# A change to a kernel

A Trainium2 kernel in raw Bass. Each change is traced through the code before it is run; then its result is given, and at the end why.

## The inputs

The reference program's inputs, by name, type and shape:

~~~text
x: float32 [32, 64, 1024]
itok_B_0_15: int32 [32]
itok_B_0_2: int32 [32]
itok_B_3_7: int32 [32]
L0_cond_weights: float32 [16, 64, 64]
L1_cond_weights: float32 [16, 64, 64]
L2_cond_W: float32 [1024, 1024]
L2_cond_lora_A: float32 [5, 1024, 32]
L2_cond_lora_B_w: float32 [1024, 32]
L3_cond_weight: float32 [8, 1024, 1024]
~~~

## The kernel

This version passes the check below. Parts that the changes do not touch are left out, as marked.

~~~python
import contextlib
import functools
import itertools
import numpy as np
import concourse.bass as bass
from concourse import mybir
F32 = mybir.dt.float32
F32R = mybir.dt.float32r
I32 = mybir.dt.int32
ALU = mybir.AluOpType
ACT = mybir.ActivationFunctionType
AX = mybir.AxisListType
P = 128
B, T, D = 32, 64, 1024
NC_, NL, R, NA = 16, 5, 32, 8
KT = D // P
PAIRS = B // 2
CH = 4
CT = B * T // CH
CB = B // CH
CP = PAIRS // CH
# ... lines 22 to 27 left out
SEL = 4
RING = 12
UNIT = 2 * D
HALF = KT // 2
# ... lines 32 to 59 left out
def build(nc, xt, indices, w0t, w1, wt, lora_a, lora_b, w3t, plan_c, eye_c, out):
    at = [1152]
    def sb(name, shape, dtype, offset=None):
        size = 4 * int(np.prod(shape[1:]))
        if offset is None:
            offset = at[0]
            at[0] += (size + 31) // 32 * 32
        return nc.alloc_sbuf_tensor_at(name, shape, dtype, offset=offset)
    xT = sb("xT", [P, KT, B * T], F32)
    aT_at = at[0]
    aT = sb("aT", [P, 2, KT, CT], F32R)
    ring_at = at[0]
    ring = sb("ring", [P, RING * UNIT], F32R)
    raw = sb("raw", [P, RAW, D], F32)
    stage_at = at[0]
    stage = sb("stage", [P, 2, D], F32)
    st_at = at[0]
    st = sb("st", [P, 2, 2, P], F32R)
    eye = sb("eye", [P, P + T], F32)
    plan = sb("plan", [1, HEAD + SLOTS], I32)
    toks = sb("toks", [1, 3, B], I32)
    cells_at = at[0]
    cells = sb("cells", [B, CELLS], F32)
    leaf_b = sb("leaf_b", [P, 2 * P], F32R)
    last_mix = sb("last_mix", [P, P], F32, offset=cells_at)
    last_row = raw[:, 0, :]
    asked = sb("asked", [B, B], I32)
    mix_tab = stage[:, 0, :]
    w1_s, w0_s = stage[:, 1, 0:D // 2], stage[:, 1, D // 2:D]
    by_parity = lambda ap: ap.rearrange("p g (c e n) -> p g c e n", e=2, n=T)
# ... lines 90 to 98 stand in the diff
    low_split = sb("low_split", [P, 2, CT], F32R, offset=b_at + 4 * CT)
    assert b_at + 4 * 3 * CT <= ring_at
    tiles_of = lambda half: slice(HALF, KT) if half == 1 else slice(0, HALF)
    cols_of = lambda half: slice(D // 2, D) if half == 1 else slice(0, D // 2)
    chunk = lambda c: slice(CT * c, CT * (c + 1))
    four = lambda ap: ap.rearrange("p (k n) -> p k n", k=HALF)
    ring_f = sb("ring_f", [P, RING * UNIT], F32, offset=ring_at)
# ... lines 106 to 112 stand in the diff
    both_of = lambda q: ring[:, 2 * UNIT * q:2 * UNIT * (q + 1)].rearrange("p (t k n) -> p t k n", t=2, k=HALF)
    kw = four(raw[:, 0:2, :].rearrange("p a n -> p (a n)"))
    stg = four(raw[:, 2:4, :].rearrange("p a n -> p (a n)"))
    b_raw = raw[:, 0, :]
    b_less = raw[:, 1, 0:CT]
    leaf_b_raw = raw[:, 1, CT:CT + 2 * P]
    a_raw = raw[:, 2:4, :].rearrange("p a n -> p (a n)")[:, 0:NL * KT * R]
    w1t, w2t, keep, b11 = out_block(2, 2), out_block(2, 3), out_block(1, 3), out_block(1, 2)
    later = w2t
    kw_flat, stg_flat = (raw[:, n:n + 2, :].rearrange("p a n -> p (a n)") for n in (0, 2))
    s1_flat = ring_f[:, (2 * w_slot(4) + 1) * UNIT:(2 * w_slot(4) + 2) * UNIT]
    flat_block = lambda src, a, half: src[a:a + 1, 2 - half:3 - half].rearrange("a b p k n -> p (a b k n)")
    diagonal_of = lambda ap: ap.rearrange("p (k m n) -> p (k m) n", k=HALF, n=P)[:, 0:HALF * HALF:HALF + 1, :]
# ... lines 126 to 131 stand in the diff
    first_unit = [as_leaf_w(ring[:, D // 2 * n:D // 2 * (n + 1)]) for n in range(4)]
    a22_r = four(ring[:, UNIT:2 * UNIT])
    quarter_r = lambda o, i: a22_r[:, 2 * (i - 1):2 * i, 2 * P * (o - 1):2 * P * o]
# ... lines 135 to 142 left out
    leaf_x_raw = {"B11": block4(1, 1), "T1": block4(1, 1), "T3": block4(1, 2), "B21": block4(2, 1), "T4": block4(2, 1),
                  "B22": block4(2, 2), "T2": block4(2, 2)}
    LEAF_UNITS = {"B11": 10, "T1": 11, "B21": 6, "T3": 7, "T2": 8, "B22": 9, "T4": 2}
    x_parts = lambda u: [ring[:, UNIT * u + D * n:UNIT * u + D * (n + 1)].rearrange("p (k n) -> p k n", k=2) for n in range(2)]
    leaf_x = {name: x_parts(u) for name, u in LEAF_UNITS.items()}
    LEAF = (("L1", "A11", "B11"), ("L5", "S1", "T1"), ("L2", "A12", "B21"), ("L6", "S2", "T2"), ("L3", "S4", "B22"),
            ("L7", "S3", "T3"), ("L4", "A22", "T4"))
# ... lines 150 to 156 left out
    ps = [nc.alloc_psum_tensor(f"ps{i}", [P, 2, 512], F32) for i in range(4)]
    ps_low = ps[2]
    l2_banks = [ps[i][:, j, :] for i in (0, 1, 3) for j in range(2)]
    NB = len(l2_banks)
    LEAF_AT = 4 * HALF
    def ps_l2(phase, j, o):
        return l2_banks[(HALF * (2 * phase + j) + o) % NB]
    ps_x, ps_y, ps_z = ([l2_banks[(LEAF_AT + 2 * n + o) % NB] for o in range(2)] for n in range(3))
    def bank_free(n):
        for name, first, count in (("c11", 0, KT), ("u3", KT, KT), ("R11", LEAF_AT, 2), ("R21", LEAF_AT + 2, 2),
                                   ("R12", LEAF_AT + 4, 2), ("c12", LEAF_AT + NB, KT)):
# ... lines 168 to 177 left out
    TAIL = (slice(768, 896), slice(896, D))
    def tail_ps(p, half):
        return (acc(p)[:, 1, 0:128], acc(1 - p)[:, 1, 0:128])[half]
# ... lines 181 to 187 stand in the diff
    for j in range(2):
        events += [(name, j, o) for name in ("P6", "P7") for o in range(HALF)]
    events += [(name, 0, o) for name, _, _ in LEAF for o in range(2)]
    for j in range(2):
        events += low_events(2 + j)
# ... lines 193 to 201 stand in the diff
    in_stg = lambda name: 16 * (IN_STG.index(name) + 1)
    sem = {}
    def s(name):
        if name not in sem:
            sem[name] = nc.alloc_semaphore(name)
        return sem[name]
    def wait_l2(eng, event):
        eng.wait_ge(s("l2"), at_event[event])
# ... lines 210 to 217 left out
    def adapter_raw(t):
        return in_two(raw[:, (t + 2) % RAW, :])
    def adapter_loaded(t, n):
# ... lines 221 to 226 stand in the diff
        return eng.value_load(plan[0:1, HEAD + slot:HEAD + slot + 1], min_val=0, max_val=2 ** WORD - 1)
    def get(word, field):
        return (word >> field[0]) & (2 ** field[1] - 1)
    def batches(word):
        return [get(word, BATCH0), get(word, BATCH1)]
    def ring_place(eng, word, field):
        return nc.s_assert_within(eng.snap(get(word, field) * (HALF * UNIT)), 0, (RING - HALF) * UNIT)
    def head(eng, i, lo, hi):
        return eng.value_load(plan[0:1, i:i + 1], min_val=lo, max_val=hi)
# ... lines 236 to 238 left out
    def end_slot(eng, n_slots):
# ... lines 240 to 242 left out
        return m, half, *(eng.value_load(plan[0:1, bass.ds(m + (HEAD - back), 1)], min_val=0, max_val=2 ** WORD - 1)
                          for back in range(2))
    def within(eng, value, lo, hi):
        return nc.s_assert_within(eng.snap(value), lo, hi)
    def out_part(row, part, rows=slice(0, T)):
        return out[bass.ds(row, 1), rows, END_COLS[part]].rearrange("a t d -> (a t) d")
    with nc.Block() as block:
        @block.sync
        def _(sp):
            block_of = lambda src, a, half: src[a:a + 1, 2 - half:3 - half].rearrange("a b p k n -> p (a b k) n")
            x_block = lambda half, c: block_of(xt, c, half)
            w_block = lambda out_half, in_half: block_of(wt, 2 - out_half, in_half)
            def load_x(n, half, c):
# ... lines 256 to 261 stand in the diff
                sp.dma_start(raw_of(w_slot(w)), w_block(out_half, in_half)).then_inc(s(f"w_in{w}"), 16)
            def load_stg(half, c):
                sp.dma_start(stg, x_block(half, c)).then_inc(s("stg"), 16)
            def load_kw(src):
                sp.dma_start(kw, src).then_inc(s("kw"), 16)
            def load_keep(c):
                sp.dma_start(keep, x_block(2, c)).then_inc(s("keep"), 16)
            for k in range(HALF):
                one = slice(k, k + 1)
                sp.dma_start(raw_of(w_slot(0))[:, one, :], w_block(1, 1)[:, one, :]).then_inc(s(f"w_in0_{k}"), 16)
                if k:
                    sp.dma_start(raw_of(x_slot(0))[:, one, :], x_block(1, 0)[:, one, :]).then_inc(s(f"x_in0_{k}"), 16)
# ... lines 274 to 276 left out
            load_x(1, 1, 1)
            sp.dma_start(a_raw, lora_a).then_inc(s("stg"), 16)
            load_x(2, 2, 0)
            sp.dma_start(b_raw, lora_b).then_inc(s("kw"), 16)
# ... lines 281 to 283 left out
            def load_later(half, c):
                sp.dma_start(later, x_block(half, c)).then_inc(s("later"), 16)
# ... lines 286 to 288 left out
            load_x(3, 2, 1)
# ... lines 290 to 292 left out
            sp.dma_start(b11, x_block(1, 0)).then_inc(s("b11"), 16)
            sp.wait_ge(s("seed"), HALF)
            sp.dma_start(t4_of(0), x_block(2, 0)).then_inc(s("B21_0"), 16)
            wait_l2(sp, ("C11", 1, 3))
            sp.dma_start(a22, w_block(2, 2)).then_inc(s("a22"), 16)
            sp.wait_ge(s("x_lo"), HALF * 6)
            load_keep(3)
            sp.wait_ge(s("w_lo"), HALF * 4)
            load_later(1, 3)
            sp.wait_ge(s("T4"), 1)
# ... lines 303 to 320 stand in the diff
                    sp.wait_ge(s("w_lo"), n * KT + (t + WBASE - RAW + 1))
                    src = w3t[bass.ds(e, 1), t * P:(t + 1) * P, :].rearrange("a p (q n) -> p (a q) n", q=2)
                    sp.dma_start(adapter_raw(t), src).then_inc(s(f"raw{t % RAW}"), 16)
            def first_adapters(k, t0):
# ... lines 325 to 331 stand in the diff
                    sp.dma_start(adapter_raw(t), src).then_inc(s(f"raw{t % RAW}"), 16)
            def store(p, word, name, summed=False):
                rows, single = batches(word), get(word, SINGLE)
                with sp.If(single < 1):
                    for h in range(2):
                        if summed:
                            sp.wait_ge(s("end_sum"), h + 1)
                        sp.dma_start(out[bass.ds(rows[h], 1), :, :].rearrange("a t d -> (a t) d"),
                                     stage[h * T:(h + 1) * T, p, :]).then_inc(s(name), 16)
                with sp.Else():
                    if summed:
                        sp.wait_ge(s("end_sum"), 2)
                    for t in range(0, T, T // 2):
                        sp.dma_start(out[bass.ds(rows[0], 1), t:t + T // 2, :].rearrange("a t d -> (a t) d"),
                                     stage[t:t + T // 2, p, :]).then_inc(s(name), 16)
            def store_last(p, rows, single):
                def store_cols(h, cols, name):
                    sp.dma_start(out[bass.ds(rows[h], 1), :, cols].rearrange("a t d -> (a t) d"),
# ... lines 350 to 379 left out
            for i in range(ENDS):
                word = step(i, word)
                if i == LOOK:
                    m, _, end_word, ahead = end_slot(sp, n_slots)
# ... lines 384 to 388 left out
            def last(p):
# ... lines 390 to 398 left out
        def _(pool):
            pool.wait_ge(s("eye"), 16)
            as_f32 = lambda ap: ap.bitcast(F32)
# ... lines 402 to 407 left out
            def slot_lo(i, word, tiles=(0, KT)):
# ... lines 409 to 411 left out
                for h in range(2):
                    pool.wait_ge(s("s_hi"), before_it + h + 1)
                    pool.tensor_tensor(x3_split(i, ks, P + h * T, T), xT[:, ks, bass.ds(which[h] * T, T)],
                                       as_f32(x3_split(i, ks, h * T, T)), ALU.subtract).then_inc(s("s_lo"), 1)
            def mixers(i, word):
# ... lines 417 to 421 left out
                for h, b in enumerate(batches(word)):
# ... lines 423 to 426 left out
                    pool.tensor_copy(st[:, i % 2, h, 0:T], as_f32(tab[:, bass.ds(c, 1), 0:T])).then_inc(s("st"), 1)
                    pool.wait_ge(s("st"), 4 * i + 2 * h + 1)
                    pool.tensor_copy(st[own, i % 2, h, T:P], as_f32(tab[own, bass.ds(c, 1), T:P])).then_inc(s("st"), 1)
# ... lines 430 to 451 left out
            pool.wait_ge(s("stg"), in_stg("B11_0"))
            pool.dma_start(stg_flat, flat_block(xt, 2, 1), accum_op=ALU.add).then_inc(s("T1"), 16)
            pool.wait_ge(s("w_in4"), 16)
            pool.dma_start(s1_flat, kw_flat, accum_op=ALU.add).then_inc(s("S1_sum"), 16)
            pool.wait_ge(s("S1_sum"), 16)
            pool.dma_start(kw_flat, flat_block(wt, 1, 2), accum_op=ALU.add).then_inc(s("S4"), 16)
            v = diagonal_of(s1_flat)
# ... lines 459 to 466 stand in the diff
            adapter_eyes(0, 0)
            word = slot_word(pool, 0)
            slot_lo(0, word, (0, HALF))
# ... lines 470 to 472 left out
            def step(i, earlier, word):
# ... lines 474 to 479 left out
                for w in ([], [earlier, word])[i] if i < 2 else [word]:
                    with pool.If(get(w, LOAD_A) > 0):
                        adapter_eyes(HALF, pool.snap(get(w, THIS)))
                    with pool.If(get(w, MORE) > 0):
                        adapter_eyes(0, pool.snap(get(w, THIS) + 1))
# ... lines 485 to 496 left out
        def _(act):
            act.dma_start(raw_of(x_slot(0))[:, 0, :], xt[0, 1, :, 0, :]).then_inc(s("x_in0_0"), 16)
            act.dma_start(eye[:, :], eye_c).then_inc(s("eye"), 16)
            act.dma_start(toks[:, :, :], indices).then_inc(s("toks"), 16)
            act.dma_start(asked[:, :], indices[:, 2, :].to_broadcast([B, B])).then_inc(s("consts"), 16)
            act.dma_start(cells[:, 0:C_SIZE], plan_c).then_inc(s("consts"), 16)
            as_f32 = lambda ap: ap.bitcast(F32)
            def w_hi(w, src, ks=slice(0, HALF)):
                act.activation(hi_of(w_slot(w))[:, ks, :], src[:, ks, :], ACT.Copy).then_inc(s("w_hi"), ks.stop - ks.start)
            def x_hi(n, src, ks=slice(0, HALF)):
                act.activation(hi_of(x_slot(n))[:, ks, :], src[:, ks, :], ACT.Copy).then_inc(s("x_hi"), ks.stop - ks.start)
            halves = (slice(0, 2), slice(2, HALF))
            def w_loaded(w):
                act.wait_ge(s(f"w_in{w}"), 16)
                for ks in halves:
                    w_hi(w, raw_of(w_slot(w)), ks)
            def x_loaded(n):
                act.wait_ge(s(f"x_in{n}"), 16)
                for ks in halves:
                    x_hi(n, raw_of(x_slot(n)), ks)
            def x_from(n, src, name, value):
                act.wait_ge(s(name), value)
                if src is not None:
# ... lines 520 to 529 stand in the diff
                    l = act.value_load(toks[0:1, 1, b:b + 1], min_val=0, max_val=NL - 1)
# ... lines 531 to 536 stand in the diff
            def low_cols(c):
                wait_l2(act, ("low", c, CP - 1))
                act.activation(low[:, :].rearrange("p (j n) -> p j n", n=P), low_parts_of(1), ACT.Copy).then_inc(s("low_cols"), 1)
# ... lines 540 to 547 stand in the diff
            def copy_out(event, phase, j, dst, name, os=range(HALF)):
                for o in os:
                    wait_l2(act, (event, j, o))
                    act.activation(dst[:, o, :], ps_l2(phase, j, o), ACT.Copy).then_inc(s(name), 1)
# ... lines 552 to 555 left out
            def seed(j, os):
                for o in os:
                    act.wait_ge(s("t1"), HALF * j + o + 1)
                    act.wait_ge(*bank_free(nth_bank(1, j, o)))
                    act.activation(ps_l2(1, j, o), out_block(2, j)[:, o, :], ACT.Copy).then_inc(s("seed"), 1)
            def leaf_w_hi(name):
                act.activation(leaf_w[name][0], leaf_w_raw(name), ACT.Copy).then_inc(s("leaf_w_hi"), 1)
# ... lines 563 to 565 left out
            def leaf_x_hi(name, before, sum_of=None):
# ... lines 567 to 571 left out
                act.activation(leaf_x[name][0], leaf_x_raw[name], ACT.Copy).then_inc(s("leaf_x_hi"), 1)
            def leaf_seed():
                for o in range(2):
                    wait_l2(act, ("L1", 0, o))
                    act.wait_ge(*bank_free(LEAF_AT + 2 + o))
                    act.activation(ps_y[o], ps_x[o], ACT.Copy).then_inc(s("leaf_seed"), 1)
            def leaf_out(event, src, dst, name):
                for o in range(2):
                    wait_l2(act, (event, 0, o))
                    act.activation(dst[:, o, :], src[o], ACT.Copy).then_inc(s(name), 1)
            def w_from(w, src, name, value):
                act.wait_ge(s(name), value)
# ... lines 584 to 589 left out
            act.activation(hi_of(w_slot(0))[:, 0, P:], raw_of(w_slot(0))[:, 0, P:], ACT.Copy).then_inc(s("w_hi_off"), 1)
            act.wait_ge(s("A11"), 1)
            act.activation(hi_of(w_slot(0))[:, 0, 0:P], raw_of(w_slot(0))[:, 0, 0:P], ACT.Copy).then_inc(s("w_hi"), 1)
# ... lines 593 to 600 left out
            act.wait_ge(s("stg"), in_stg("a"))
            act.activation(a_tab[:, :, :, 0, :].rearrange("p l k r -> p (l k) r"),
                           a_raw.rearrange("p (a r) -> p a r", r=R), ACT.Copy).then_inc(s("a_tab"), 1)
            x_loaded(2)
            act.wait_ge(s("mm"), 2)
            for e in range(2):
                rows = slice(T * e, T * (e + 1))
                act.activation(mix_tab_of(rows, e), by_parity(ps_low[rows, :, :])[:, :, :, e, :], ACT.Copy).then_inc(s("mix_tab"), 1)
            act.wait_ge(s("kw"), 16)
            act.activation(b_split[:, :], b_raw, ACT.Copy, scale=0.5).then_inc(s("b_split"), 1)
# ... lines 611 to 614 left out
            act.activation(b_diff[:, :], b_less, ACT.Copy, scale=0.5).then_inc(s("b_split"), 1)
            act.wait_ge(s("leaf_b"), 1)
            act.activation(leaf_b[:, :], leaf_b_raw, ACT.Copy, scale=0.5).then_inc(s("leaf_b"), 1)
            low_highs(0)
            act.wait_ge(s("a_tab"), 2)
            act.wait_ge(s("toks"), 16)
# ... lines 621 to 639 left out
            wait_l2(act, ("low", 1, 3))
# ... lines 641 to 654 left out
            x_from(7, keep, "T3", 2)
            u3(0, (3,))
            leaf_x_hi("B11", x_last[5])
            act.wait_ge(s("x_lo"), HALF * 8)
            u2(1, first_two)
            leaf_x_hi("T1", x_last[5], "T1")
            u2(1, last_two)
            leaf_x_hi("B21", x_last[6])
            leaf_x_hi("T3", x_last[6], "T3")
            act.wait_ge(s("T4"), 2)
            u3(1)
            leaf_x_hi("B22", x_last[7])
            leaf_seed()
            leaf_x_hi("T2", x_last[7], "T2")
            act.wait_ge(s("leaf_x"), in_leaf_x("lo T2"))
            leaf_out("L5", ps_z, out_block(2, 1)[:, 2:4, :], "R22")
            leaf_x_hi("T4", w_last[3], "T4")
# ... lines 672 to 690 stand in the diff
            wait_l2(act, ("C22", 1, 1))
            for t in range(HALF):
                adapter_hi(t, in_two(unit(KT + t, 0)), 0)
            def slot_hi(i, word, tiles=(0, KT)):
# ... lines 695 to 698 left out
                for h in range(2):
                    act.activation(x3_split(i, ks, h * T, T), xT[:, ks, bass.ds(which[h] * T, T)], ACT.Copy).then_inc(s("s_hi"), 1)
            def rows_hi(p):
                for h in range(2):
                    own = slice(h * T, (h + 1) * T)
                    act.activation(r_tile(h)[own, :], acc(p)[own, :, :].rearrange("p a n -> p (a n)"), ACT.Copy)\
                       .then_inc(s("r_hi"), 1)
            def mixed_cols(p, word):
                single = get(word, SINGLE)
# ... lines 708 to 728 left out
            act.activation(tab[:, :, 0:T], mix_tab.rearrange("p (c n) -> p c n", n=T), ACT.Copy).then_inc(s("tab_hi"), 1)
# ... lines 730 to 757 left out
            def last_rows(p, part):
                act.wait_ge(s("end_left"), part + 1)
                act.activation(last_row[:, END_COLS[part]], end_acc(p, part), ACT.Copy).then_inc(s("end_rows"), 1)
            def last(p):
# ... lines 762 to 773 left out
                act.activation(stage[:, p, END_COLS[1]], end_ps(p, 1), ACT.Copy).then_inc(s("end_out2"), 1)
                act.wait_ge(s("tail_mixed"), 2)
                act.activation(stage[:, p, TAIL[1]], tail_ps(p, 1), ACT.Copy).then_inc(s("end_out2"), 1)
# ... lines 777 to 797 left out
        def _(dve):
            as_f32 = lambda ap: ap.bitcast(F32)
            dve.wait_ge(s("x_in0_0"), 16)
            dve.tensor_copy(hi_of(x_slot(0))[:, 0, :], raw_of(x_slot(0))[:, 0, :]).then_inc(s("x_hi"), 1)
# ... lines 802 to 818 left out
            def x_lo(n, src=None, ks=slice(0, HALF)):
# ... lines 820 to 822 left out
                dve.tensor_tensor(lo_of(q)[:, ks, :], src[:, ks, :], as_f32(hi_of(q)[:, ks, :]), ALU.subtract)\
                   .then_inc(s("x_lo"), ks.stop - ks.start)
            halves = (slice(0, 2), slice(2, HALF))
# ... lines 826 to 828 left out
            def x_los(n, src=None):
                for ks in halves:
                    x_lo(n, src, ks)
            def t3(j):
                dve.wait_ge(s("keep"), 16 * (j + 1))
                if j == 0:
                    dve.wait_ge(s("stg"), in_stg("B12_0"))
                else:
                    dve.wait_ge(s("later"), 16)
                dve.tensor_tensor(keep, keep, later if j else stg, ALU.add).then_inc(s("T3"), 1)
            def t2(j):
# ... lines 840 to 842 left out
                else:
                    dve.wait_ge(s("stg"), in_stg("B11_1"))
                dve.tensor_tensor(stg, stg if j else b11, keep, ALU.add).then_inc(s("T2"), 1)
            def t4(j):
# ... lines 847 to 852 left out
                dve.tensor_tensor(t4_of(j), later if j else t4_of(0), stg, ALU.add).then_inc(s("T4"), 1)
            def leaf_w_sum(name, a, b, op):
                dve.tensor_tensor(leaf_w_raw(name), a, b, op).then_inc(s("leaf_w"), 1)
            def leaf_w_lo(name):
                dve.wait_ge(s("leaf_w_hi"), in_w_hi(name))
                hi, lo = leaf_w[name]
                dve.tensor_tensor(lo, leaf_w_raw(name), as_f32(hi), ALU.subtract).then_inc(s("leaf_w"), 1)
# ... lines 860 to 878 left out
            def leaf_x_lo(name):
                dve.wait_ge(s("leaf_x_hi"), in_x_hi(name))
                hi, lo = leaf_x[name]
                dve.tensor_tensor(lo, leaf_x_raw[name], as_f32(hi), ALU.subtract).then_inc(s("leaf_x"), 1)
            def leaf_add(event, src, other, dst, name, after=None):
                for o in range(2):
                    if after is not None:
                        dve.wait_ge(s(after[0]), after[1] + o)
                    if event is not None:
                        wait_l2(dve, (event, 0, o))
                    dve.tensor_tensor(dst[:, o, :], src[o], other[:, o, :], ALU.add).then_inc(s(name), 1)
            def tiles2(ap):
                return [ap[:, o, :] for o in range(2)]
            def s2():
                dve.wait_ge(s("w1t"), 16)
                dve.wait_ge(s("w2t"), 16)
                dve.wait_ge(s("kw"), 32)
                dve.tensor_tensor(kw, w1t, kw, ALU.subtract).then_inc(s("S2"), 1)
                dve.wait_ge(s("S2"), 1)
                dve.tensor_tensor(kw, kw, w2t, ALU.subtract).then_inc(s("S2"), 1)
            def s3():
                dve.wait_ge(s("S2"), 2)
                dve.tensor_tensor(w2t, w2t, w1t, ALU.subtract).then_inc(s("S3"), 1)
            def add_out(event, phase, j, src, dst, name, os=range(HALF)):
                for o in os:
                    wait_l2(dve, (event, j, o))
                    dve.tensor_tensor(dst[:, o, :], ps_l2(phase, j, o), src[:, o, :], ALU.subtract).then_inc(s(name), 1)
            c22 = lambda j: add_out("C22", 2, j, out_block(2, j + 2), out_block(2, j + 2), "c22")
            c12 = lambda j: add_out("C12", 2, j, out_block(1, j + 2), out_block(1, j + 2), "c12")
            def low_sum(c):
                v = low[:, :].rearrange("p (j n) -> p j n", n=P)
                dve.wait_ge(s("low_cols"), c + 1)
                dve.tensor_tensor(v, low_parts_of(0), v, ALU.add).then_inc(s("low_sum"), 1)
            def low_lows(c):
                for h, src in ((0, 0), (1, 2)):
                    dve.wait_ge(s("low_hi"), 5 * c + h + 1)
# ... lines 915 to 920 stand in the diff
            def plan_steps():
                used, done = [C_SIZE], [0]
                def cell(*shape):
# ... lines 924 to 974 left out
                first, order, last = cell(NA), cell(NA), cell(NA)
# ... lines 976 to 1062 left out
            def take(n=None):
                for _ in itertools.islice(making, n):
                    pass
# ... lines 1066 to 1072 left out
            for k in range(HALF):
# ... lines 1074 to 1080 left out
                if k == 2:
                    dve.wait_ge(s("toks"), 16)
# ... lines 1083 to 1087 left out
            dve.tensor_tensor(a_tab[:, :, :, 1, :].rearrange("p l k r -> p (l k) r"), a_raw.rearrange("p (a r) -> p a r", r=R),
                              as_f32(a_tab[:, :, :, 0, :].rearrange("p l k r -> p (l k) r")), ALU.subtract).then_inc(s("a_tab"), 1)
            x_los(2)
            dve.wait_ge(s("a_tab"), 2)
            for b, l in enumerate(loras):
                dve.tensor_copy(a_sel[:, b // 2, :, b % 2, :, :].rearrange("p k t r -> p k (t r)"),
                                as_f32(a_tab[:, bass.ds(l, 1), :, :, :].rearrange("p l k t r -> p (l k) (t r)")))\
                   .then_inc(s("a_sel0"), 1)
            w_los(1, raw_of(w_slot(1)))
            dve.wait_ge(s("kw"), 16)
            dve.tensor_tensor(b_less, b_raw[:, cols_of(1)], b_raw[:, cols_of(2)], ALU.subtract).then_inc(s("b_less"), 1)
            dve.tensor_tensor(leaf_b_raw, b_raw[:, 0:2 * P], b_raw[:, 2 * P:4 * P], ALU.subtract).then_inc(s("leaf_b"), 1)
# ... lines 1100 to 1102 left out
            for n, (v, src) in enumerate(((b_split, b_raw), (b_diff, b_less))):
                if n:
                    dve.wait_ge(s("b_split"), 3)
                dve.scalar_tensor_tensor(v[3 * R:, :], src[3 * R:, :], 0.5, as_f32(v[3 * R:, :]),
                                         ALU.mult, ALU.subtract).then_inc(s("b_split"), 1)
            low_lows(0)
            dve.wait_ge(s("leaf_b"), 2)
            dve.scalar_tensor_tensor(leaf_b[3 * R:, :], leaf_b_raw[3 * R:, :], 0.5, as_f32(leaf_b[3 * R:, :]),
                                     ALU.mult, ALU.subtract).then_inc(s("leaf_b"), 1)
# ... lines 1112 to 1137 left out
            leaf_x_sum("T1", block4(1, 2), block4(1, 1), ALU.subtract, "lo B11")
            leaf_x_sum("T3", block4(2, 2), block4(1, 2), ALU.subtract, "T1")
            leaf_x_lo("T1")
            mix_twice()
            take(3)
            leaf_x_lo("B21")
            leaf_x_lo("T3")
            take(3)
            leaf_x_lo("B22")
            leaf_x_sum("T2", block4(2, 2), block4(1, 1), ALU.subtract, "lo B22")
            leaf_x_sum("T4", block4(2, 1), block4(2, 2), ALU.subtract, "T2")
            leaf_x_lo("T2")
            v11, v21, v12, v22 = (out_block(2, 2 + j)[:, 2 * q:2 * q + 2, :] for j in range(2) for q in range(2))
            r11, r21, r12, r22 = (out_block(2, j)[:, 2 * q:2 * q + 2, :] for j in range(2) for q in range(2))
            leaf_add(None, tiles2(r22), v22, r22, "V22", ("R22", 1))
            leaf_x_lo("T4")
            leaf_add("L2", ps_x, v11, r11, "R11", ("u3", 1))
            x_los(8, stg)
            w_los(4, raw_of(w_slot(4)))
# ... lines 1157 to 1176 stand in the diff
                    dve.wait_ge(s("w_hi"), n * KT + (WBASE + t + 1))
                    dve.tensor_tensor(in_two(unit_of(t, 1)), adapter_raw(t), as_f32(in_two(unit_of(t, 0))), ALU.subtract)\
                       .then_inc(s("w_lo"), 1)
# ... lines 1180 to 1183 left out
            dve.tensor_tensor(tab[:, :, T:P], mix_tab.rearrange("p (c n) -> p c n", n=T), as_f32(tab[:, :, 0:T]), ALU.subtract)\
               .then_inc(s("tab_lo"), 1)
            n_slots = head(dve, N_SLOTS, SURE, SLOTS)
            def rows_lo(p, r_hi):
                for h in range(2):
                    own, other = slice(h * T, (h + 1) * T), slice((1 - h) * T, (2 - h) * T)
                    dve.wait_ge(s("r_hi"), r_hi + h + 1)
                    dve.tensor_tensor(r_tile(h)[other, :], acc(p)[own, :, :].rearrange("p a n -> p (a n)"),
                                      as_f32(r_tile(h)[own, :]), ALU.subtract).then_inc(s("r_lo"), 1)
            def mixed_sum(p, word, cols, name):
                single = get(word, SINGLE)
# ... lines 1195 to 1223 left out
            def last(p):
# ... lines 1225 to 1232 left out
            for i in range(ENDS):
                earlier, word = step(i, earlier, word)
                if i == LOOK:
                    m, half, _, ahead = end_slot(dve, n_slots)
# ... lines 1237 to 1247 left out
        def _(pe):
# ... lines 1249 to 1257 left out
            def leaf(nth, dst, start, ready=None, extra=()):
# ... lines 1259 to 1262 left out
                for o in range(2):
                    if ready is not None:
                        pe.wait_ge(*ready(o))
                    for k in range(2):
# ... lines 1267 to 1269 left out
                        last = pe.matmul(dst[o], w_lo[:, k, cs], x_hi[:, k, :], start=False, stop=k == 1 and not extra,
                                         skip_group_check=True)
                    if extra:
                        lhs, col, j = extra
                        last = delta(lhs, col + P * o, j, dst[o])
                    last.then_inc(s("l2"), 1)
            def main(w, n, dst, o, start, stop, ks=range(HALF)):
                whole_wait = o == 0
                qw, qx = w_slot(w), x_slot(n)
                for k in ks:
                    if whole_wait:
                        pe.wait_ge(s("w_lo"), HALF * w + (k // 2 + 1) * 2)
                        pe.wait_ge(s("x_lo"), HALF * n + (k // 2 + 1) * 2)
                    cs = slice(P * o, P * (o + 1))
                    pe.matmul(dst, hi_of(qw)[:, k, cs], hi_of(qx)[:, k, :], start=start and k == 0, stop=False, skip_group_check=True)
                    pe.matmul(dst, hi_of(qw)[:, k, cs], lo_of(qx)[:, k, :], start=False, stop=False, skip_group_check=True)
                    last = pe.matmul(dst, lo_of(qw)[:, k, cs], hi_of(qx)[:, k, :], start=False, stop=stop and k == HALF - 1,
                                     skip_group_check=True)
                return last
            def product(w, n, phase, j, start, stop, ready, os=range(HALF)):
                for o in os:
# ... lines 1291 to 1294 left out
                    main(w, n, ps_l2(phase, j, o), o, start, stop).then_inc(s("l2"), 1)
            def low_rank(c, upper, lower):
                if c:
                    pe.wait_ge(s("low_sum"), c)
                else:
                    pe.wait_ge(s("mix_tab"), 2)
                pe.wait_ge(s("x_lo"), HALF * (max(upper, lower) + 1))
                for j in range(CP):
                    pair = CP * c + j
                    pe.wait_ge(s("a_sel" if c else "a_sel0"), 2 * (pair + 1 - (CP if c else 0)))
                    for k in range(KT):
                        x = both_of(x_slot(upper if k >= HALF else lower))
                        last = pe.matmul(ps_low[:, j // 2, 2 * P * (j % 2):2 * P * (j % 2 + 1)],
# ... lines 1308 to 1316 stand in the diff
                    pe.wait_ge(s("leaf_b"), 3)
            def delta(lhs, col, j, dst, stop=True):
                return pe.matmul(dst, lhs[:, col:col + P], low_split[:, j, :], start=False, stop=stop, skip_group_check=True)
            def delta1(j, phase, o):
                return delta(b_split, D // 2 + P * o, j, ps_l2(phase, j, o)).then_inc(s("l2"), 1)
            def delta2(j, phase, o, stop=True):
                return delta(b_split, P * o, j, ps_l2(phase, j, o), stop).then_inc(s("l2"), 1)
            w, x = (hi_of(w_slot(0)), lo_of(w_slot(0))), (hi_of(x_slot(0)), lo_of(x_slot(0)))
            for k in range(HALF):
                for a, b in ((0, 0), (0, 1), (1, 0)):
# ... lines 1327 to 1330 left out
                    elif high:
                        pe.wait_ge(s("w_hi"), k + 1)
                        pe.wait_ge(s("x_hi"), k + 1)
                    elif b:
                        pe.wait_ge(s("x_lo"), k + 1)
                    else:
                        pe.wait_ge(s("w_lo"), k + 1)
                    for o in (1, 2, 3, 0) if high and k == 0 else range(HALF):
                        if high and k == 0 and o == 0:
                            pe.wait_ge(s("w_hi"), 1)
                        last = pe.matmul(ps_l2(0, 0, o), w[a][:, k, P * o:P * (o + 1)], x[b][:, k, :],
                                         start=high and k == 0, stop=k == HALF - 1 and a == 1, skip_group_check=True)
                        if k == HALF - 1 and a:
                            last.then_inc(s("l2"), 1)
            pe.wait_ge(s("w01i"), 2)
            for c in range(0, NC_ // 2, 2):
                two = slice(T * c, T * (c + 2))
                for g in range(2):
                    rows = slice(g * T, (g + 1) * T)
                    last = pe.matmul(ps_low[:, g, two], w0_s[rows, two], w1_s[rows, two], start=True, stop=True)
            last.then_inc(s("mm"), 2)
            product(0, 1, 0, 1, True, True, None, (0, 1))
            for j in range(2):
                low_rank(j, j, 2 + j)
                for o in range(HALF):
                    pe.wait_ge(s("t1"), HALF * j + o + 1)
                    main(1, 2 + j, ps_l2(0, j, o), o, False, False)
# ... lines 1358 to 1367 left out
            leaf(0, ps_x, True, lambda o: bank_free(LEAF_AT + o))
            leaf(1, ps_z, True, lambda o: bank_free(LEAF_AT + 4 + o), (b_split, 2 * P, 1))
            leaf(2, ps_x, False, lambda o: (s("leaf_seed"), o + 1), (b_split, 0, 0))
            leaf(3, ps_y, False, lambda o: (s("leaf_seed"), o + 1))
            leaf(4, ps_z, False, lambda o: (s("R22"), o + 1), (leaf_b, 0, 1))
            leaf(5, ps_y, False, lambda o: (s("U2"), o + 1))
            leaf(6, ps_y, False, lambda o: (s("U3"), o + 1), (b_split, 2 * P, 0))
            for j in range(2):
# ... lines 1376 to 1383 stand in the diff
                low_ready(2 + j)
                delta2(j, 2, 0)
                main(*p5, False, False, (2, 3))
                for o in range(1, HALF):
# ... lines 1388 to 1394 stand in the diff
            def slot_record(i):
                return record(slot_word(pe, i))
            def record(word):
                return (pe.snap(get(word, THIS) * KT), [ring_place(pe, word, f) for f in (PLACE_A, PLACE_B)],
                        get(word, SINGLE))
            def products(i, mine, passes, tiles):
                count8, offs, _ = mine
                for k in range(*tiles):
# ... lines 1403 to 1406 left out
                    for j, (start, part) in enumerate(passes):
# ... lines 1408 to 1410 left out
                        for n in range(2):
                            last = pe.matmul(acc(i)[:, n, :], x3_split(i, k, start, P),
# ... lines 1413 to 1415 left out
                    last.then_inc(s("steps"), 1)
# ... lines 1417 to 1424 left out
            def mix(p, single, st_count=None, lo_count=None):
                def mixed(h, dst, start, stop):
# ... lines 1427 to 1429 left out
                    for n in range(2):
                        last = pe.matmul(dst[:, n, :], st[:, p, h, :], r_tile(h)[:, 512 * n:512 * (n + 1)],
# ... lines 1432 to 1470 left out
            def slot_tail(i, earlier, mine):
                if i:
                    if i > 1:
                        pe.wait_ge(s("staged"), 2 * (i - 1))
                    else:
                        pe.wait_ge(s("low_sum"), CH)
                    mix((i - 1) % 2, earlier, 4 * i, 2 * i)
                slot_part(i, mine, True)
            def end_products(p, passes, part, tiles=(0, KT)):
                count8, offs, _ = end_record
                cols = END_COLS[part]
                for k in range(*tiles):
# ... lines 1483 to 1485 left out
                    for j, (start, split) in enumerate(passes):
                        last = pe.matmul(end_acc(p, part), x3_split(p, k, start, P),
                                         ring[:, bass.ds(off + (split * D + cols.start), cols.stop - cols.start)],
                                         start=(k == 0 and j == 0), stop=(k == KT - 1 and j == len(passes) - 1))
                if tiles[1] == KT:
                    last.then_inc(s("end_left"), 1)
# ... lines 1492 to 1569 left out
~~~

## The check

Each version is built for the chip and then run in the instruction-level simulator with its race detector on. The run must end, and the outputs must be finite and agree with the reference within bounds. A version can fail by a data race, a semaphore race, a deadlock, NaN or inf, wrong values, a read of memory that it has not written, or a refusal by the build. The simulator fills memory that was never written with NaN and refuses most reads of bytes that still belong to an earlier tile. The race detector takes semaphore waits and drains, with what follows from them, as order. Queue order serves between TensorE's matmuls and transposes, except in the row-tile case below; on another engine it does not order a compute instruction's write after an earlier compute instruction's read, whatever the distance. It also counts as data races, when nothing orders them, two engines on one PSUM bank and 32-partition quadrant, reads included; two matmuls from different row tiles of one tiling mode into one bank and quadrant; and two Pool instructions in which different Q7 cores both read or both write the same 16 partitions, the cores being counted from each operand's start partition. A wait on an engine's compute instruction covers its earlier compute instructions. Most reads of SBUF or PSUM bytes last written under another tensor's name are refused, padding included.

## Change 1, to the kernel above

~~~diff
--- before.py
+++ after.py
@@ -90,9 +90,12 @@
     mix_tab_of = lambda rows, e: by_parity(mix_tab[rows, :].rearrange("p (g n) -> p g n", g=2))[:, :, :, e, :]
     b_split = sb("b_split", [P, D], F32R, offset=stage_at + 4 * D)
     low = sb("low", [P, CT], F32, offset=st_at)
+    low_whole = sb("low_whole", [P, 2, P], F32R, offset=st_at)
     a_tab = sb("a_tab", [P, NL, KT, 2, R], F32R, offset=aT_at)
     sel_at = aT_at + 4 * NL * KT * 2 * R
     a_sel = sb("a_sel", [P, SEL, KT, 2, 2, R], F32R, offset=sel_at)
+    a_tab_f = sb("a_tab_f", [P, NL, KT, R], F32, offset=aT_at)
+    a_sel_f = sb("a_sel_f", [P, B // 2, KT, R], F32, offset=sel_at)
     leaf_sel = sb("leaf_sel", [P, 6, 2, 2 * P], F32R, offset=sel_at)
     b_at = aT_at + 4 * (NL * KT * 2 * R + SEL * KT * 4 * R)
     b_diff = sb("b_diff", [P, CT], F32R, offset=b_at)
@@ -106,7 +109,7 @@
     def out_block(half, c):
         return xT[:, tiles_of(half), chunk(c)]
     w_slot = lambda w: (1, 0, 2, 1, 2, 1)[w]
-    x_slot = lambda n: (3, 4, 5, 3, 4, 5, 3, 4, 5, 3, 4, 4, 5, 3)[n]
+    x_slot = lambda n: (3, 4, 5, 3, 4, 5, 3, 4, 5, 3, 4, 3)[n]
     hi_of = lambda q: four(ring[:, 2 * UNIT * q:2 * UNIT * q + UNIT])
     lo_of = lambda q: four(ring[:, 2 * UNIT * q + UNIT:2 * UNIT * (q + 1)])
     raw_of = lambda q: four(ring_f[:, 2 * UNIT * q + UNIT:2 * UNIT * (q + 1)])
@@ -126,6 +129,7 @@
     eye4 = eye[:, 0:P].unsqueeze(1).to_broadcast([P, HALF, P])
     t4_of = lambda j: out_block(2, j)
     x9_raw = raw_of(1)
+    b12_raw = (raw_of(4), raw_of(5))
     a22 = raw_of(0)
     quarter = lambda o, i: a22[:, 2 * (i - 1):2 * i, 2 * P * (o - 1):2 * P * o]
     as_leaf_w = lambda ap: ap.rearrange("p (k n) -> p k n", k=2)
@@ -181,7 +185,8 @@
     def end_ps(p, part):
         return (acc(1 - p)[:, 0, :], acc(p)[:, 0, 0:256])[part]
     events = []
-    low_events = lambda c: [("low", c, n) for n in range(CP)]
+    GROUP = P // R
+    low_events = lambda c: [("low", c, n) for n in range(CP if c < 2 else CB // GROUP)]
     events += [("P1", 0, o) for o in range(HALF)] + [("P1", 1, 0), ("P1", 1, 1)] + low_events(0)
     events += [("C11", 0, o) for o in range(HALF)] + [("P1", 1, 2), ("P1", 1, 3)] + low_events(1)
     events += [("C11", 1, o) for o in range(HALF)]
@@ -193,9 +198,11 @@
         events += [(name, j, o) for name in ("C22", "C12") for o in range(HALF)]
     at_event = {e: n + 1 for n, e in enumerate(events)}
     x_last = [("low", 0, 3), ("low", 1, 3), ("C11", 0, 3), ("C11", 1, 3), ("P6", 0, 3), ("P7", 0, 3), ("P6", 1, 3), ("P7", 1, 3),
-              ("C22", 0, 1), ("C12", 0, 3), ("low", 2, 3), ("C22", 1, 1), ("low", 3, 3), ("C12", 1, 3)]
-    x_before = lambda n: {8: ("L5", 0, 1), 9: ("L7", 0, 1), 10: ("L3", 0, 1), 11: x_last[10], 12: x_last[8],
-                          13: x_last[9]}.get(n) or x_last[n - 3]
+              ("C22", 0, 1), ("C12", 0, 3), ("C22", 1, 1), ("C12", 1, 3)]
+    x_before = lambda n: {8: ("L5", 0, 1), 9: ("L7", 0, 1), 10: ("low", 2, 1), 11: x_last[9]}.get(n) or x_last[n - 3]
+    b12_before = (("L3", 0, 1), x_last[8])
+    LOW_HI, LOW_LO = (5, 10, 18, 26), (2, 4, 8, 12)
+    split_free = lambda j: ("L4" if j == 0 else "L3", 0, 1)
     w_last = [("P1", 1, 3), ("C11", 1, 3), ("P6", 1, 3), ("P7", 1, 3), ("C22", 1, 1), ("C12", 1, 3)]
     w_before = lambda w: max(v for v in range(w) if w_slot(v) == w_slot(w))
     IN_STG = ("a", "B12_0", "B11_1", "B11_0", "B11_1 again")
@@ -221,6 +228,10 @@
         return s(f"raw{t % RAW}"), n * 32 + 16 * (t // RAW + 1)
     def low_parts_of(part):
         return ps_low[:, :, :].rearrange("p a (j t n) -> p (a j) t n", t=2, n=P)[:, :, part, :]
+    def in_groups(ap):
+        return ap.rearrange("p (g n) -> p g n", n=T)
+    def of_group(ap, i):
+        return ap.rearrange("p (g i n) -> p g i n", i=GROUP, n=T)[:, :, i, :]
     def of_batch(ap, h):
         return ap.rearrange("p (j h n) -> p j h n", h=2, n=T)[:, :, h, :]
     def slot_word(eng, slot):
@@ -256,6 +267,9 @@
                 if n >= 3:
                     wait_l2(sp, x_before(n))
                 sp.dma_start(raw_of(x_slot(n)), x_block(half, c)).then_inc(s(f"x_in{n}"), 16)
+            def load_b12(j):
+                wait_l2(sp, b12_before[j])
+                sp.dma_start(b12_raw[j], x_block(1, 2 + j)).then_inc(s(f"b12_{j}"), 16)
             def load_w(w, out_half, in_half):
                 if w >= 3:
                     wait_l2(sp, w_last[w_before(w)])
@@ -303,18 +317,21 @@
             load_stg(1, 1)
             sp.wait_ge(s("T3"), 2)
             load_later(2, 1)
+            sp.wait_ge(s("a_sel0"), 2 * CP)
+            sp.wait_ge(s("a_sel"), 2 * CP)
+            sp.dma_start(a_tab_f.rearrange("p l k r -> p (l k r)"), lora_a).then_inc(s("a_tab_f"), 16)
             sp.wait_ge(s("T4"), 2)
             sp.wait_ge(s("x_lo"), HALF * 7)
             load_stg(1, 0)
             load_w(4, 1, 1)
             wait_l2(sp, w_last[3])
             sp.dma_start(x9_raw, x_block(2, 2)).then_inc(s("x_in9"), 16)
-            load_x(10, 1, 2)
+            load_b12(0)
             sp.wait_ge(s("x_lo"), HALF * 9)
             load_stg(1, 1)
             sp.wait_ge(s("w_lo"), HALF * 6)
             load_kw(x_block(2, 3))
-            load_x(12, 1, 3)
+            load_b12(1)
             def load_adapter(n, t0):
                 e = sp.value_load(plan[0:1, bass.ds(n + ADAPTER, 1)], min_val=0, max_val=NA - 1)
                 for t in range(t0, t0 + HALF):
@@ -325,7 +342,8 @@
                 e = head(sp, ADAPTER + k, 0, NA - 1)
                 for t in range(t0, t0 + HALF):
                     if k == 0 and t < RAW:
-                        sp.wait_ge(s("x_lo"), HALF * (12 if t < 2 else 14))
+                        sp.wait_ge(s("x_lo"), HALF * (11 if t < 2 else 12))
+                        wait_l2(sp, ("low", 3, 1))
                     else:
                         sp.wait_ge(s("w_lo"), KT * k + t + WBASE - RAW + 1)
                     src = w3t[bass.ds(e, 1), t * P:(t + 1) * P, :].rearrange("a p (q n) -> p (a q) n", q=2)
@@ -459,8 +477,10 @@
             pool.tensor_tensor(v, v, eye4, ALU.add).then_inc(s("S1"), 1)
             pool.wait_ge(s("stg"), in_stg("B11_1 again"))
             pool.dma_start(stg_flat, flat_block(xt, 3, 1), accum_op=ALU.add).then_inc(s("T1"), 16)
-            pool.wait_ge(s("low_lo"), 2 * CH)
-            pool.wait_ge(s("low_hi"), 5 * CH)
+            wait_l2(pool, split_free(0))
+            pool.memset(low_split[R:2 * R, :, :].bitcast(F32), 0.0).then_inc(s("low_zero"), 1)
+            pool.wait_ge(s("low_lo"), LOW_LO[-1])
+            pool.wait_ge(s("low_hi"), LOW_HI[-1])
             pool.memset(st[:, :, :, :].bitcast(F32), 0.0).then_inc(s("zeroed"), 1)
             pool.wait_ge(s("plan"), 1)
             pool.memset(last_mix[:, :], 0.0).then_inc(s("zeroed"), 1)
@@ -520,10 +540,8 @@
                     wait_l2(act, x_before(n))
                 for ks in halves:
                     x_hi(n, raw_of(x_slot(n)) if src is None else src, ks)
-            def select(pair, leaf=None):
-                if leaf:
-                    wait_l2(act, leaf)
-                elif pair >= SEL:
+            def select(pair):
+                if pair >= SEL:
                     wait_l2(act, ("low", (pair - SEL) // CP, (pair - SEL) % CP))
                 for h in range(2):
                     b = 2 * pair + h
@@ -531,6 +549,20 @@
                     act.activation(a_sel[:, pair % SEL, :, h, :, :].rearrange("p k t r -> p k (t r)"),
                                    as_f32(a_tab[:, bass.ds(l, 1), :, :, :].rearrange("p l k t r -> p (l k) (t r)")),
                                    ACT.Copy).then_inc(s("a_sel"), 1)
+            def select_f(b):
+                l = act.value_load(toks[0:1, 1, b:b + 1], min_val=0, max_val=NL - 1)
+                act.activation(a_sel_f[:, b - B // 2, :, :].rearrange("p k r -> p (k r)"),
+                               a_tab_f[:, bass.ds(l, 1), :, :].rearrange("p l k r -> p (l k r)"), ACT.Copy).then_inc(s("a_sel"), 1)
+            def low_out_whole(c):
+                j = c % 2
+                wait_l2(act, ("low", c, 1))
+                act.activation(low_whole[:, 0, :], ps_low[:, j, 0:P], ACT.Copy).then_inc(s("low_cols"), 1)
+                wait_l2(act, split_free(j))
+                act.wait_ge(s("low_cols"), c + 1)
+                for dst in (0, 3):
+                    for i in range(GROUP):
+                        act.activation(of_group(low_split[R * dst:R * (dst + 1), j, :], i),
+                                       in_groups(as_f32(low_whole[R * i:R * (i + 1), 0, :])), ACT.Copy).then_inc(s("low_hi"), 1)
             def low_out(c):
                 low_cols(c)
                 low_highs(c)
@@ -540,8 +572,6 @@
             def low_highs(c):
                 j = c % 2
                 act.wait_ge(s("low_sum"), c + 1)
-                if c >= 2:
-                    wait_l2(act, ("L4" if j == 0 else "L3", 0, 1))
                 for h, src, dst, n in ((0, 0, 0, 2), (1, 2, 2, 1), (1, 2, 0, 2), (0, 0, 3, 1), (1, 2, 3, 1)):
                     act.activation(of_batch(low_split[R * dst:R * (dst + n), j, :], h),
                                    of_batch(low[R * src:R * (src + n), :], h), ACT.Copy).then_inc(s("low_hi"), 1)
@@ -672,19 +702,19 @@
             x_from(8, stg, "T1", 16)
             leaf_out("L6", ps_y, out_block(2, 1)[:, 0:2, :], "U2")
             w_from(4, None, "S1", 1)
-            for pair in range(8, 12):
-                select(pair, ("L6", 0, 1))
+            act.wait_ge(s("a_tab_f"), 16)
+            wait_l2(act, ("L6", 0, 1))
+            for b in range(B // 2, B // 2 + CB):
+                select_f(b)
             x_from(9, x9_raw, "x_in9", 16)
-            x_loaded(10)
             wait_l2(act, ("L4", 0, 1))
             w_from(5, kw, "S4", 16)
-            low_out(2)
-            x_from(11, stg, "T1", 32)
-            for pair in range(12, 16):
-                select(pair)
-            x_loaded(12)
-            x_from(13, kw, "kw", 48)
-            low_out(3)
+            low_out_whole(2)
+            x_from(10, stg, "T1", 32)
+            for b in range(B // 2 + CB, B):
+                select_f(b)
+            x_from(11, kw, "kw", 48)
+            low_out_whole(3)
             def adapter_hi(t, dst, count8):
                 act.wait_ge(s("a_eye"), count8 + (t + 1))
                 act.activation(dst, adapter_raw(t), ACT.Copy).then_inc(s("w_hi"), 1)
@@ -915,6 +945,16 @@
                     rows = slice(R * src, R * (src + 1))
                     dve.tensor_tensor(of_batch(low_split[2 * R:3 * R, c % 2, :], h), of_batch(low[rows, :], h),
                                       as_f32(of_batch(low_split[rows, c % 2, :], h)), ALU.subtract).then_inc(s("low_lo"), 1)
+            def low_parts_whole(c):
+                j = c % 2
+                dve.wait_ge(s("low_cols"), c + 1)
+                dve.tensor_tensor(low_whole[:, 1, :], ps_low[:, j, 0:P], as_f32(low_whole[:, 0, :]), ALU.subtract)\
+                   .then_inc(s("low_sum"), 1)
+                wait_l2(dve, split_free(j))
+                dve.wait_ge(s("low_sum"), c + 1)
+                for i in range(GROUP):
+                    dve.tensor_copy(of_group(low_split[2 * R:3 * R, j, :], i),
+                                    in_groups(as_f32(low_whole[R * i:R * (i + 1), 1, :]))).then_inc(s("low_lo"), 1)
             def low_parts(c):
                 low_sum(c)
                 low_lows(c)
@@ -1157,20 +1197,18 @@
             leaf_add("L7", ps_y, r22, r22, "U3", ("V22", 1))
             leaf_add(None, tiles2(r12), v12, r12, "V12", ("U2", 1))
             x_los(9, x9_raw)
-            x_los(10)
             leaf_add("L4", ps_y, v21, r21, "R21")
+            leaf_add("L3", ps_z, r12, r12, "R12", ("V12", 1))
+            take(2)
+            low_parts_whole(2)
             dve.wait_ge(s("x_lo"), HALF * 10)
             w_los(5, kw)
-            leaf_add("L3", ps_z, r12, r12, "R12", ("V12", 1))
-            low_parts(2)
-            take(2)
             c22(0)
-            x_los(11, stg)
+            x_los(10, stg)
             take()
-            x_los(12)
             c12(0)
-            x_los(13, kw)
-            low_parts(3)
+            x_los(11, kw)
+            low_parts_whole(3)
             c22(1)
             def adapter_lo(tiles, n, unit_of):
                 for t in range(*tiles):
@@ -1308,9 +1346,25 @@
                                          a_sel[:, pair % SEL, k, :, :, :].rearrange("p h t r -> p (h t r)"),
                                          x[:, :, k % HALF, P * j:P * (j + 1)], start=(k == 0), stop=(k == KT - 1))
                     last.then_inc(s("l2"), 1)
+            def low_rank_whole(c):
+                j = c % 2
+                halves = ((x9_raw, "x_in9", 16), (kw, "kw", 48))[j], (b12_raw[j], f"b12_{j}", 16)
+                for _, name, value in halves:
+                    pe.wait_ge(s(name), value)
+                for g in range(CB // GROUP):
+                    pe.wait_ge(s("a_sel"), 2 * CP + CB * j + GROUP * (g + 1))
+                    for k in range(KT):
+                        for i in range(GROUP):
+                            b = GROUP * g + i
+                            last = pe.matmul(ps_low[R * i:R * (i + 1), j, T * g:T * (g + 1)], a_sel_f[:, CB * j + b, k, :],
+                                             halves[k // HALF][0][:, k % HALF, T * b:T * (b + 1)], start=(k == 0),
+                                             stop=(k == KT - 1), tile_position=(0, R * i), skip_group_check=True)
+                    last.then_inc(s("l2"), 1)
             def low_ready(c):
-                pe.wait_ge(s("low_lo"), 2 * (c + 1))
-                pe.wait_ge(s("low_hi"), 5 * (c + 1))
+                pe.wait_ge(s("low_lo"), LOW_LO[c])
+                pe.wait_ge(s("low_hi"), LOW_HI[c])
+                if c >= 2:
+                    pe.wait_ge(s("low_zero"), 1)
                 if c in (0, 2):
                     pe.wait_ge(s("b_split"), 4 if c else 3)
                 if c == 0:
@@ -1376,8 +1430,8 @@
                 for o in range(HALF):
                     place_free(2, j, o)
                     if o == 2:
-                        low_rank(2 + j, 10 + 2 * j, 9 + 4 * j)
-                    p5 = (4, 8 + 3 * j, ps_l2(2, j, o), o)
+                        low_rank_whole(2 + j)
+                    p5 = (4, 8 + 2 * j, ps_l2(2, j, o), o)
                     if o < HALF - 1:
                         main(*p5, True, False)
                 main(*p5, True, False, (0, 1))
@@ -1388,7 +1442,7 @@
                     delta2(j, 2, o)
                 for o in range(HALF):
                     pe.wait_ge(s("c22"), HALF * j + o + 1)
-                    last = main(5, 9 + 4 * j, ps_l2(2, j, o), o, False, False)
+                    last = main(5, 9 + 2 * j, ps_l2(2, j, o), o, False, False)
                     if j == 1:
                         last.then_inc(s("steps"), 1)
                     delta(b_diff, P * o, j, ps_l2(2, j, o)).then_inc(s("l2"), 1)
~~~

### Trace

**Step 1. The diff, hunk by hunk.**
- `low_whole` is an F32R alias at `st_at`, over `low`. `a_tab_f` [P,5,8,32] and `a_sel_f` [P,16,8,32] are F32 aliases at `aT_at` and `sel_at`.
- `x_slot` shrinks to 12 entries.
- `b12_raw` is the lo halves of ring slots 4 and 5.
- `low_events` has 2 events for c ≥ 2.
- `x_last` and `x_before` are renumbered. `b12_before`, `LOW_HI`, `LOW_LO` and `split_free` are new.
- The views `in_groups` and `of_group` are new.
- SP: `load_b12` is new, `lora_a` is reloaded into `a_tab_f`, and the `first_adapters` waits change.
- Pool: a memset of `low_split[R:2R]` is added, with semaphore `low_zero`.
- ACT: `select_f` and `low_out_whole` are new. x slots 10 and 12 are dropped.
- DVE: `low_parts_whole` is new and the sequence is reordered.
- PE: `low_rank_whole` is new, with fp32 operands and column tiles. `low_ready` and the x indices change.

**Step 2. Space.** `a_tab` holds 5·8·2·32·4 = 10240 B and `a_sel` holds 4·8·128·4 = 16384 B. `a_sel_f` holds 16·8·32·4 = 16384 B and ends exactly at `b_at`. `a_tab_f` holds 5120 B and `low_whole` 1024 B, both inside their hosts. All three are aliases, so nothing grows.

**Step 3. Counts.**
- CB = 8 and GROUP = 4.
- `low_hi` gains 2·4 = 8 per whole chunk, giving 10, 18, 26, as in `LOW_HI`.
- `low_lo` gains 4 per whole chunk, giving 4, 8, 12, as in `LOW_LO`.
- `a_sel` stands at 8 after pairs 4 to 7 and then gains 1 per `select_f`. PE waits for 8+8j+4(g+1), that is 12, 16, 20, 24, which are all reached.
- `x_lo` ends at 4·12 = 48, the largest value `first_adapters` asks for.
- `low_rank_whole` raises `l2` twice per chunk, matching `low_events`.

**Step 4. PSUM accesses of chunk 2.** `ps_low` is `ps[2]`, and `ps_low[:, j, :]` is one bank of 512 fp32. For c = 2, j = 0.

ACT runs:
- `wait_l2(act, ("low", 2, 1))`
- `act.activation(low_whole[:, 0, :], ps_low[:, j, 0:P], ...)`, raising `low_cols` to 3

DVE waits for `low_cols` ≥ 3 before it reads the same bank, so the two reads do not overlap. PE writes bank 1 for c = 3 and has no need of a `low_sum` wait against bank 0.

Is bank 0 free of the chunk 1 readers when PE writes it? PE passed `low_ready(1)`, which waits for `low_lo` ≥ 4. That follows `low_sum(1)` on DVE, which itself waited on `low_cols` ≥ 2. The call for c = 1 stands in lines 1358 to 1367, which are left out.

**Step 5. Accumulation flags.** For g = 0, k = 0, i = 0..3, each `start=True` matmul writes 32 partitions at 32i. The Trainium skill, "PSUM — Partial Sum Buffer", states that such a matmul clears the written-bits of its bank only on the quadrants it writes, so the four groups are independent. The start for g = 1 clears the bits of columns 0:64 after g = 0 has finished, and the data stay. All four matmuls use row tile 0, so the row-tile conflict does not arise. `tile_position=(0, R * i)` equals the output's start partition.

**Step 6. `low_whole` against `low`.** ACT writes `low_whole[:, 0, :]` after event ("low",2,1). The earlier readers of `low` are `low_highs(1)` and `low_lows(1)`. PE waited on both in `low_ready(1)`, before the event, which orders them.

For c = 3, ACT overwrites `low_whole[:, 0, :]` after ("low",3,1). Before that event PE ran `low_ready(2)`, which waits for `low_hi` ≥ 18 and `low_lo` ≥ 8. Those counts cover ACT's own eight reads and DVE's subtraction and copies. DVE's rewrite of `low_whole[:, 1, :]` waits for `low_cols` ≥ 4 and inherits the same chain.

**Step 7. `low_split` writes.** ACT writes rows 0:32 and 96:128, DVE rows 64:96, and Pool rows 32:64 of both j. The last earlier readers are the leaf extras, L3 (j = 1) and L4 (j = 0). The leaf order is L1, L5, L2, L6, L3, L7, L4, so Pool's wait on `split_free(0)` = L4 covers both. PE waits for `low_zero` ≥ 1 in `low_ready(2)`. The memset goes through `.bitcast(F32)` under the name `low_split`. Token `of_group(..., i)` lands at column 64·(4g+i), the column of batch b = 4g+i.

Can Pool reach the memset in time? It first waits for "B11_1 again". SP issues that load after `load_b12(0)` (L3) and `x_lo` ≥ 36, both of which come before chunk 2. No cycle forms. The next Pool memset, on `st`, waits for `low_lo` ≥ 12, which lies downstream of `low_zero` through PE.

**Step 8. `a_tab_f` and `a_sel_f`.** The DMA waits for `a_sel0` ≥ 8 and `a_sel` ≥ 8, the readers of `a_tab`. ACT waits for `a_tab_f` ≥ 16 before it reads.

`a_sel_f` overlays `leaf_sel`, which holds 6·2·256·4 = 12288 B. The first eight `select_f` calls write bytes 0 to 8191 after L6. The old pairs 8 to 11 wrote all 16384 B after that same event, so the new range is a subset. The second eight calls follow `wait_l2(act, ("L4",0,1))` on ACT. PE reads index 8j+b only after the counts of step 3.

**Step 9. Ring slots.**
- `x_hi(10)` writes slot 4 hi after ("low",2,1).
- `x_lo(10)` overwrites slot 4 lo, which is `b12_raw[0]`. The wait in lines 820 to 822 is left out. DVE has however passed `low_cols` ≥ 3, which follows ("low",2,1).
- `load_b12(0)` writes unit 9, the B22 leaf unit, after L3, its reader.
- `load_b12(1)` writes slot 5 lo after ("C22",0,1). `main(*p5, False, False, (2, 3))` for o = 3 ends before that event's `delta2`.
- x11 goes to slot 3 after ("C12",0,3), the last use of x9.

These DMAs write under `ring_f`, and PE reads them under `ring_f`.

**Step 10. Raw x9 and `kw`.** PE now reads `x9_raw`, slot 1 lo, and `w_los(5, kw)` overwrites it, since `w_slot(5)` = 1. On DVE, `low_parts_whole(2)` now precedes it and has waited for `low_cols` ≥ 3, so PE's reads are finished. `x_lo` ≥ 40 covers DVE's own read. `w_from(5, ...)` writes only the hi half.

PE reads `kw` for j = 1 after `kw` ≥ 48. The adapter loads into `raw` wait on ("low",3,1).

Is there a cycle through `load_kw`? It needs `w_lo` ≥ 24, from `w_los(5)`, which needs chunk 2 only. `w_hi(5)` is issued on ACT before `low_out_whole(2)`. `x_from(10)` needs `T1` ≥ 32, and that Pool DMA precedes the new memset. The chain therefore resolves.

**Step 11. Legality.** Both matmul operands are F32, with K = 128, M = 32 and N = 64, into fp32 PSUM. DVE's subtraction takes one PSUM input and one SBUF input, both from partition 0. The copies move 32 partitions between quadrant starts 0, 32, 64 and 96, through dim 0.

**Step 12. Values.** Rows of `low_split` hold hi, zero, lo, hi. The content of `lora_b`'s four blocks is not printed. The old layout placed the two parts at rows 0 and 32 and the lo at row 64, with hi again at row 96. The new layout keeps those roles, with the whole sum in the first part and zero in the second.

**Step 13. Weighing.** No certain fault was found. The riskiest new access is `w_los(5, kw)` overwriting `x9_raw`, which PE now reads directly. It is closed by `dve.wait_ge(s("low_cols"), c + 1)` in `low_parts_whole(2)`. The remaining doubt lies in the numerical layout of step 12 and the `leaf_sel` overlay of step 8. The forecast is a pass.

Verdict before the run: it passes the check (chance of passing: 62 in 100).

### Result

The version passed the check. It also gave the right result on a Trainium2 chip.

## Why change 1 passed

A near version failed with a data race:

~~~text
PsumBankConflict: PSUM bank conflict (core 0): DVE READ(ps2) and the earlier Activation READ(ps2) both use PSUM bank 4, partitions 0-31, and nothing orders them: the earlier instruction is Activation instruction #141 and engine DVE is only synchronized with Activation instructions through #136.
Prior Instruction I-7262 : ACT Activation out=[dt.float32r@low_split_71_set+98304:[[1024, 32], [256, 2], [1, 64]]] in=[dt.float32@ps2_set:[[1024, 32], [1, 128]], 0, 1, 0] func=ActivationFunctionType.Copy  update:S[low_hi]++1
[cut]
~~~

From that version to this one:

~~~diff
--- before.py
+++ after.py
@@ -559,8 +559,9 @@
                 act.activation(low_whole[:, 0, :], ps_low[:, j, 0:P], ACT.Copy).then_inc(s("low_cols"), 1)
                 wait_l2(act, split_free(j))
+                act.wait_ge(s("low_cols"), c + 1)
                 for dst in (0, 3):
                     for i in range(GROUP):
                         act.activation(of_group(low_split[R * dst:R * (dst + 1), j, :], i),
-                                       in_groups(ps_low[R * i:R * (i + 1), j, 0:P]), ACT.Copy).then_inc(s("low_hi"), 1)
+                                       in_groups(as_f32(low_whole[R * i:R * (i + 1), 0, :])), ACT.Copy).then_inc(s("low_hi"), 1)
             def low_out(c):
                 low_cols(c)
~~~

The weakest place is the evacuation of `ps_low[:, j, 0:P]`, one bank of `ps2` that both ACT and DVE read. In `low_out_whole` ACT reads the bank once, into `low_whole[:, 0, :]`, raising `low_cols`. In `low_parts_whole` DVE reads it only after `dve.wait_ge(s("low_cols"), c + 1)`. ACT's 2·4 = 8 later copies into `low_split` read `low_whole` in SBUF, so that wait covers every ACT access to the bank. `act.wait_ge(s("low_cols"), c + 1)` orders those copies after ACT's own write of `low_whole`; a version without it: not run.

In the near version the eight copies read `ps_low[R * i:R * (i + 1), j, 0:P]` after `low_cols` was raised, so DVE's wait did not reach them. The message shows it: prior instruction I-7262 reads `ps2` on partitions 0-31 and updates `low_hi`; it is Activation #141, while DVE is synchronized through #136. The gap of 5 likely makes it the fifth copy (dst = 3, i = 0); the offset 98304 = 96·1024 fits. The DVE read is likely the subtraction.

The rule comes from the message and agrees with the Trainium skill, "PSUM — Partial Sum Buffer": two engines on one bank and 32-partition quadrant collide, reads against reads included. The near version on a chip: not run.

The trace in hindsight. The forecast was right. Step 4 decided it, closing ACT's and DVE's reads of the bank with `low_cols` ≥ 3. It did not state that ACT's eight later copies read `low_whole` rather than PSUM, which the closure needs; step 6 counts them as such. Step 13 ranked the `x9_raw` overwrite as riskiest, while the near version broke at step 4's bank. Steps 4, 6, 8, 9 and 12 rested on left-out lines or unprinted data: the `low_ready(1)` call, the readers of `leaf_sel`, the wait in `x_lo`, the blocks of `lora_b`. The correct outputs settle the layout doubt of step 12; the race detector's pass settles the `leaf_sel` overlay for the check.

To carry over. When a change has ScalarE and VectorE both read one PSUM bank and quadrant, list every read of it by the first engine and check that what the second waits on covers the last of them, since reads against reads conflict too.
